# A change to a kernel

A Trainium2 kernel in Tile for eight cores. Each change is traced through the code before it is run; then its result is given, and at the end why.

## The inputs

From the reference program:

~~~python
kernel_name = 'mk_seq_preln_d1_jaxref_r8_eccf03'
~~~

The reference program's inputs, by name, type and shape, before any split over the cores:

~~~text
L0_attn_hidden_states: bfloat16 [1, 1024, 512]
L0_attn_qkv_w: bfloat16 [12288, 512]
L0_attn_out_w: bfloat16 [512, 4096]
L0_attn_gate_w: bfloat16 [4096, 512]
L0_attn_norm_w: bfloat16 [4096]
L0_ffn_W_gate: bfloat16 [512, 8]
L0_ffn_b_gate: bfloat16 [8]
L0_ffn_W_e: bfloat16 [8, 512, 512]
L0_ffn_b_e: bfloat16 [8, 512]
~~~

## The kernel

This version passes the check below.

~~~python
import numpy as np
import ml_dtypes
from concourse import mybir
import concourse.bass as bass
F32 = mybir.dt.float32
BF16 = mybir.dt.bfloat16
F16 = mybir.dt.float16
ACT = mybir.ActivationFunctionType
OP = mybir.AluOpType
ENG = mybir.EngineType
GROUPS = [list(range(8))]
AX = ("core_a", "core_b", "hbm")
H = 4
C = 128
NCH = 8
EPS = 1e-5
PF = 528
def input_shard_spec():
    return {
        "L0_attn_qkv_w": (AX, None),
        "L0_attn_out_w": (None, AX),
        "L0_attn_gate_w": (AX, None),
        "L0_attn_norm_w": (AX,),
    }
def _tables():
    heads = 32
    base = 1.0 / 2.0 ** (8.0 / heads)
    factor = 1.0 - 1 / (32 - 1 + 1e-05) + 1e-05
    slope = (base ** (np.arange(heads) + 1.0)) * factor
    i = np.arange(C)
    diff = i[None, :] - i[:, None]
    mask = np.where(diff[None] >= 0, np.exp(-slope[:, None, None] * np.maximum(diff, 0)[None]), 0.0)
    kdec = np.exp(-slope[:, None] * (C - 1 - i)[None])
    qdec = np.exp(-slope[:, None] * (i + 1)[None])
    bd = np.exp(-slope * C)
    tab = np.zeros((8, 128, H * C + 8), np.float32)
    qd = np.zeros((8, 128, H * C), np.float32)
    for r in range(8):
        hs = slice(r * H, r * H + H)
        tab[r, :, : H * C] = mask[hs].transpose(1, 0, 2).reshape(128, H * C)
        tab[r, :, H * C : H * C + H] = kdec[hs].T
        tab[r, :, H * C + H :] = bd[hs][None]
        qd[r] = qdec[hs].reshape(1, H * C)
    p = np.arange(128)
    selr = np.zeros((128, 2, 2, 16), np.float32)
    for c in range(2):
        selr[:, c, c, :] = p[:, None] % 16 == np.arange(16)[None]
    selr = selr.reshape(128, 2, 32)
    same = (p[:, None] % 32 == np.arange(32)[None]).astype(np.float32)
    cb = np.concatenate(
        [np.eye(128, dtype=np.float32), selr.reshape(128, 64), np.tile(selr, (1, 1, 4)).reshape(128, 256), same,
         np.tile(same, (1, 4)) / 512.0], 1)
    avg = (p[:, None] % 32 == p[None] % 32) / 512.0
    m8 = 0.5 * (np.arange(8)[None] % 4 == (p // 32)[:, None])
    cf = np.concatenate([avg, m8], 1).astype(np.float32)
    return tab, qd.astype(ml_dtypes.bfloat16), cb.astype(ml_dtypes.bfloat16), cf
def kernel(tc, ins, outs):
    nc = tc.nc
    x = ins["L0_attn_hidden_states"]
    qkv_w, out_w = ins["L0_attn_qkv_w"], ins["L0_attn_out_w"]
    gate_w, norm_w = ins["L0_attn_gate_w"], ins["L0_attn_norm_w"]
    w_gate, b_gate = ins["L0_ffn_W_gate"], ins["L0_ffn_b_gate"]
    w_e, b_e = ins["L0_ffn_W_e"], ins["L0_ffn_b_e"]
    out = outs[0]
    tab_np, qd_np, cb_np, cf_np = _tables()
    tab_d = nc.inline_tensor(tab_np, name="dectab")
    qd_d = nc.inline_tensor(qd_np, name="qdectab")
    cb_d = nc.inline_tensor(cb_np, name="cbtab")
    cf_d = nc.inline_tensor(cf_np, name="cftab")
    with (
        tc.sbuf_pool(name="const", bufs=1) as cp,
        tc.sbuf_pool(name="work", bufs=2) as wp,
        tc.psum_pool(name="pp", bufs=2) as pp,
        tc.psum_pool(name="pa", bufs=1) as pa,
    ):
        cb = cp.tile([128, 608], BF16, name="cb")
        ident = cb[:, 0:128]
        selr = cb[:, 128:192].rearrange("p (c m) -> p c m", c=2)
        selr4 = cb[:, 192:448].rearrange("p (c m) -> p c m", c=2)
        same = cb[:, 448:480]
        avgb = cb[:, 480:608]
        cf = cp.tile([128, 136], F32, name="cf")
        avg, m8 = cf[:, 0:128], cf[:, 128:136]
        id16 = cp.tile([128, 128], F16, name="id16")
        xr = x[0].rearrange("(q c p) d -> q p c d", p=128, c=2)
        xt = [cp.tile([128, 2, 512], BF16, name=f"xt{q}") for q in range(4)]
        wqT = cp.tile([128, 4, 1536], BF16, name="wqT")
        wgT = cp.tile([128, 4, 512], BF16, name="wgT")
        own = cp.tile([128, H, 512], BF16, name="own")
        nc.sync.dma_start(out=xt[0][:, 0, :], in_=xr[0][:, 0, :])
        nc.scalar.dma_start(out=xt[0][:, 1, :], in_=xr[0][:, 1, :])
        nc.sync.dma_start(out=cb[:, 0:128], in_=cb_d[:, 0:128])
        pid_pool = nc.gpsimd.partition_id()
        for lo, hi in ((0, 768), (768, 1152), (1152, 1536)):
            nc.sync.dma_start_transpose(out=wqT[:, :, lo:hi], in_=qkv_w[lo:hi, :])
        tab = cp.tile([128, H * C + 8], F32, name="tab")
        nc.sync.dma_start(out=xt[1][:], in_=xr[1])
        nc.sync.dma_start_transpose(out=wgT[:], in_=gate_w[:, :])
        nc.sync.dma_start_transpose(out=own[:], in_=out_w[:, :])
        nw = cp.tile([128, H], BF16, name="nw")
        pid = nc.sync.partition_id()
        qdt = cp.tile([128, H * C], BF16, name="qdt")
        nc.sync.dma_start(out=qdt[:], in_=qd_d[bass.ds(pid, 1), :, :].rearrange("r p f -> (r p) f"))
        nc.sync.dma_start(out=xt[2][:], in_=xr[2])
        nc.sync.dma_start(out=cf[:], in_=cf_d[:, :])
        nc.sync.dma_start(out=cb[:, 128:608], in_=cb_d[:, 128:608])
        we = [cp.tile([128, 4, 512], BF16, name=f"we{e}") for e in range(8)]
        def load_we(lo, hi):
            for e in range(lo, hi):
                nc.sync.dma_start(out=we[e][:], in_=w_e[e].rearrange("(k p) h -> p k h", p=128))
        load_we(0, 5)
        xown = cp.tile([128, 4, 128], BF16, name="xown")
        xo = x[0].rearrange("(q c s t) (j f) -> s c j t q f", q=4, c=2, s=8, t=16, j=4)
        for j in range(4):
            for c in range(2):
                nc.sync.dma_start(
                    out=xown[j * 32 + c * 16 : j * 32 + c * 16 + 16, :, :],
                    in_=xo[bass.ds(pid, 1), c, j, :, :, :].rearrange("s t q f -> (s t) q f"),
                )
        wg = cp.tile([128, 4, 8], BF16, name="wg")
        bg = cp.tile([128, 8], BF16, name="bg")
        be = cp.tile([128, 2, 512], BF16, name="be")
        def load_late():
            nc.vector.memset(wg[:, 0, 0:1], 0.0)
            with nc.allow_non_contiguous_dma(reason="router weights"):
                nc.sync.dma_start(out=wg[:], in_=w_gate[:, :].rearrange("(k p) e -> p k e", p=128))
            nc.sync.dma_start(out=bg[:], in_=b_gate[:].partition_broadcast(128))
            for i in range(4):
                nc.sync.dma_start(out=be[32 * i : 32 * i + 32, :, :],
                                  in_=b_e[:, :].rearrange("(g i) h -> i g h", i=4)[i].partition_broadcast(32))
            nc.sync.dma_start(out=xt[3][:], in_=xr[3])
            load_we(5, 8)
        ones = cp.tile([128, 512], BF16, name="ones")
        nc.vector.memset(ones[:], 1.0)
        mhalf = cp.tile([128, 1], F32, name="mhalf")
        nc.vector.memset(mhalf[:], -0.5)
        nbe = cp.tile([128, 2, 512], BF16, name="nbe")
        sx = cp.tile([128, 4], F32, name="sx")
        mx = cp.tile([128, 4], F32, name="mx")
        warm = cp.tile([128, 8], F32, name="warm")
        nc.scalar.activation(warm[:], ones[:, 0:8], ACT.Silu)
        nc.scalar.copy(id16[:], ident)
        def wT(t, k, h):
            o = h * 128 if t == 3 else (3 * h + t) * 128
            return (wgT if t == 3 else wqT)[:, k, o : o + 128]
        owT = cp.tile([128, H, 512], F16, name="owT")
        xnT = [cp.tile([128, 4, 256], F16, name=f"xnT{q}") for q in range(4)]
        qT, kT, gt, vv = {}, {}, {}, {}
        part2 = [cp.tile([128, 2, PF], BF16, name=f"part{q}") for q in range(3)]
        recv2 = [cp.tile([128, 2, PF], BF16, name=f"recv{q}") for q in range(3)]
        part1 = [cp.tile([128, 512], BF16, name=f"part3{c}") for c in range(2)]
        recv1 = [cp.tile([128, 512], BF16, name=f"recv3{c}") for c in range(2)]
        pst = cp.tile([128, 2, 16], BF16, name="pst")
        rst = cp.tile([128, 2, 16], BF16, name="rst")
        nc.gpsimd.memset(pst[:], 0.0)
        part = [[t[:, c, :] for c in range(2)] for t in part2] + [[t[:] for t in part1]]
        recv = [[t[:, c, :] for c in range(2)] for t in recv2] + [[t[:] for t in recv1]]
        pstat = [[t[:, c, 512:516] for c in range(2)] for t in part2] + [[pst[:, c, 0:4] for c in range(2)]]
        rstat = [[t[:, c, 512:516] for c in range(2)] for t in recv2] + [[rst[:, c, 0:4] for c in range(2)]]
        os32 = cp.tile([128, H], F32, name="os32")
        osum = cp.tile([128, H], F16, name="osum")
        gath = [cp.tile([32, 8, 512], BF16, name=f"gath{q}") for q in range(4)]
        for q in range(4):
            if q < 3:
                nc.gpsimd.memset(part2[q][:, :, 512:PF], 0.0)
        nws = cp.tile([128, H], F32, name="nws")
        flip = [0]
        def evac(dst, src):
            flip[0] ^= 1
            if flip[0]:
                nc.vector.tensor_copy(dst, src)
            else:
                nc.scalar.copy(dst, src)
        def pow_rsqrt(dst):
            nc.gpsimd.tensor_tensor(dst, dst, mhalf[:], OP.pow)
        lnt = {}
        def keep_warm(n, tag="po"):
            ps = pa.tile([128, 512], F32, name=tag)
            for _ in range(n):
                nc.tensor.matmul(ps[:], lhsT=ones[:, 0:128], rhs=ones[:], start=True, stop=True)
        def ln_a(q, c):
            st = wp.tile([128, 6], F32, name="st")
            mv = wp.tile([128, 2], F32, name=f"mv{c}")
            rs = wp.tile([128, 1], F32, name=f"rs{c}")
            nc.vector.bn_stats(st[:], xt[q][:, c, :])
            nc.vector.bn_aggr(mv[:], st[:])
            nc.vector.tensor_scalar(rs[:], mv[:, 1:2], EPS, None, OP.add)
            pow_rsqrt(rs[:])
            lnt[q, c] = mv, rs
        def ln_b(q, c):
            mv, rs = lnt[q, c]
            xn = wp.tile([128, 512], F16, name=f"xn{c}")
            nc.vector.tensor_scalar(xn[:], xt[q][:, c, :], mv[:, 0:1], rs[:], OP.subtract, OP.mult)
            lnt[q, c] = xn
        def tr_x(q, c, pool=pp, tag="proj"):
            ps = pool.tile([128, 4, 128], F16, name=tag)
            for k in range(4):
                nc.tensor.transpose(ps[:, k, :], lnt[q, c][:, k * 128 : (k + 1) * 128], id16[:])
            (nc.scalar.copy if q == 1 and c == 1 else nc.vector.tensor_copy)(xnT[q][:, :, c * 128 : (c + 1) * 128], ps[:])
        def tr_o(i, act):
            if act:
                nc.scalar.activation(owT[:, i, :], own[:, i, :], ACT.Copy, scale=nws[:, i : i + 1],
                                     accum_out=os32[:, i : i + 1])
            else:
                nc.vector.scalar_tensor_tensor(owT[:, i, :], own[:, i, :], nws[:, i : i + 1], ones[:], OP.mult, OP.mult,
                                               accum_out=os32[:, i : i + 1])
        def proj_t(q, t, i):
            ps = pp.tile([128, 2, 256], F32, name="proj")
            for h in range(2):
                for k in range(4):
                    nc.tensor.matmul(
                        ps[:, h, :], lhsT=wT(t, k, 2 * i + h),
                        rhs=xnT[q][:, k, :], start=(k == 0), stop=(k == 3))
            if t == 3:
                if i == 0:
                    gt[q] = wp.tile([128, H, 256], F32, name="gt")
                nc.scalar.activation(gt[q][:, 2 * i : 2 * i + 2, :], ps[:], ACT.Tanh, scale=0.5)
            else:
                d = (qT, kT)[t]
                if i == 0:
                    d[q] = wp.tile([128, H, 256], BF16, name=f"qk{t}")
                nc.scalar.activation(d[q][:, 2 * i : 2 * i + 2, :], ps[:], ACT.Silu)
        def proj_v(q, c):
            ps = pp.tile([128, 512], F32, name="proj")
            for k in range(4):
                nc.tensor.matmul(ps[:], lhsT=xnT[q][:, k, c * 128 : (c + 1) * 128],
                                 rhs=wqT[:, k, :].rearrange("p (h t d) -> p t h d", h=H, t=3)[:, 2], start=(k == 0), stop=(k == 3))
            vv[q, c] = wp.tile([128, 512], BF16, name=f"vv{c}")
            nc.scalar.activation(vv[q, c][:], ps[:], ACT.Silu)
        kvs = {}
        T = {}
        mask = tab[:, 0 : H * C]
        def s1q(c):
            q, o = c // 2, (c % 2) * 128
            qd = T["qd", c] = wp.tile([128, H, 128], BF16, name="qd")
            nc.gpsimd.tensor_tensor(qd[:], qT[q][:, :, o : o + 128], qdt[:].rearrange("p (h i) -> p h i", h=H), OP.mult)
        def s1(c):
            q, o = c // 2, (c % 2) * 128
            sc = pa.tile([128, H, 128], F32, name="sc")
            for h in range(H):
                nc.tensor.matmul(sc[:, h, :], lhsT=kT[q][:, h, o : o + 128], rhs=qT[q][:, h, o : o + 128],
                                 start=True, stop=True)
            scT = wp.tile([128, H, 128], BF16, name="scT")
            nc.vector.tensor_tensor(scT[:].rearrange("p h i -> p (h i)"), sc[:].rearrange("p h i -> p (h i)"), mask, OP.mult)
            T["sc", c] = scT
            if c > 0:
                if c != 1:
                    s1q(c)
            if c < NCH - 1:
                kt = pa.tile([128, H, 128], BF16, name="kt")
                for h in range(H):
                    nc.tensor.transpose(kt[:, h, :], kT[q][:, h, o : o + 128], ident)
                kd = wp.tile([128, H, 128], BF16, name="kd")
                for h in range(H):
                    nc.scalar.mul(kd[:, h, :], kt[:, h, :], tab[:, H * C + h : H * C + h + 1])
                T["kd", c] = kd
        def s2(c):
            if c == NCH - 1:
                return
            v, kd = vv[c // 2, c % 2], T["kd", c]
            pk = pa.tile([128, H, 128], F32, name="pk")
            for h in range(H):
                nc.tensor.matmul(pk[:, h, :], lhsT=kd[:, h, :], rhs=v[:, h * 128 : (h + 1) * 128], start=True, stop=True)
            new = wp.tile([128, H, 128], BF16, name="kv", bufs=3)
            if c == 0:
                nc.vector.tensor_copy(new[:], pk[:])
            else:
                nc.vector.tensor_tensor(new[:], pk[:], T["od", c][:], OP.add)
            kvs[c + 1] = new
            if c + 1 < NCH - 1:
                od = wp.tile([128, H, 128], F32, name="od")
                nc.gpsimd.tensor_tensor(
                    od[:], new[:], tab[:, H * C + H : H * C + 2 * H].unsqueeze(2).to_broadcast([128, H, 128]), OP.mult)
                T["od", c + 1] = od
        def s3(c):
            q, o = c // 2, (c % 2) * 128
            v, scT, old = vv[q, c % 2], T["sc", c], kvs.get(c)
            n = 2 if c == NCH - 1 else H
            ats = [pa.tile([128, n, 128], F32, name=t) for t in ("at", "sc")[: H // n]]
            for h in range(H):
                at = ats[h // n][:, h % n, :]
                nc.tensor.matmul(at, lhsT=v[:, h * 128 : (h + 1) * 128], rhs=scT[:, h, :],
                                 start=True, stop=(old is None))
                if old is not None:
                    nc.tensor.matmul(at, lhsT=old[:, h, :], rhs=T["qd", c][:, h, :], start=False, stop=True)
            g = wp.tile([128, H, 128], BF16, name="g")
            sq = wp.tile([128, H, 128], BF16, name="sq")
            def gate(i):
                hs = slice(i * n, i * n + n)
                nc.vector.scalar_tensor_tensor(g[:, hs, :], gt[q][:, hs, o : o + 128], 1.0, ats[i][:], OP.add, OP.mult)
            def square(i):
                nc.scalar.activation(sq[:, i * n : i * n + n, :], ats[i][:], ACT.Square)
            if len(ats) == 1:
                gate(0)
                square(0)
            else:
                gate(0)
                square(1)
                gate(1)
                square(0)
            T["g", c], T["sq", c] = g, sq
        def s4s(c):
            g, sq, p = T["g", c], T["sq", c], pstat[c // 2][c % 2]
            ss = pa.tile([128, 2], F32, name="sm")
            for h in range(H):
                nc.tensor.matmul(ss[:, 0:1], lhsT=sq[:, h, :], rhs=ones[:, 0:1], start=(h == 0), stop=(h == H - 1))
            for h in range(H):
                nc.tensor.matmul(ss[:, 1:2], lhsT=g[:, h, :], rhs=osum[:, h : h + 1], start=(h == 0), stop=(h == H - 1))
            nc.vector.tensor_copy(p[:, 0:2], ss[:])
            nc.vector.tensor_tensor(p[:, 2:4], ss[:], p[:, 0:2], OP.subtract)
        def s4(c):
            q = c // 2
            g, p = T["g", c], part[q][c % 2]
            halves = (("po", 0, 512),) if c < NCH - 1 else (("po", 0, 256), ("pk", 256, 256))
            for tag, o, n in halves:
                po = pa.tile([128, 512], F32, name=tag)
                for h in range(H):
                    nc.tensor.matmul(po[:, 0:n], lhsT=g[:, h, :], rhs=owT[:, h, o : o + n], start=(h == 0), stop=(h == H - 1))
                if o == 0:
                    nc.scalar.copy(p[:, 0:n], po[:, 0:n])
                else:
                    nc.vector.tensor_copy(p[:, o : o + n], po[:, 0:n])
        def send(q, c=None):
            if c == 2:
                dst, src, sem, pat = rst, pst, cc.sems[9], "R (S t) c f -> S (R t) c f"
            elif c is None:
                dst, src, sem, pat = recv2[q], part2[q], cc.sems[q], "R (S t) c f -> S (R t) c f"
            else:
                dst, src, sem, pat = recv1[c], part1[c], cc.sems[3 + 5 * c], "R (S t) f -> S (R t) f"
            inc = cc.remote_dma_broadcast_einops(dst[:], src[:], remote_sem=sem, rearrange=pat, sizes={"t": 16})
            cc.wait_inc(sem, inc, acquire=[dst[:]])
        def m1s(q):
            if ("m1p", q) not in T:
                T["m1p", q] = pa.tile([128, 132], F32, name="sm")
            st = T["m1p", q][:, 128:130]
            for c in range(2):
                for i in range(2):
                    nc.tensor.matmul(st, lhsT=selr4[:, c, :], rhs=rstat[q][c][:, 2 * i : 2 * i + 2],
                                     start=(c + i == 0), stop=(c + i == 2))
            sv = wp.tile([128, 1], F32, name="sv")
            nc.vector.tensor_scalar(sv[:], st[:, 0:1], 4096.0 * EPS, None, OP.add)
            pow_rsqrt(sv[:])
            T["sv", q] = sv
        def m1t(q):
            mn = wp.tile([128, 1], F32, name="mn")
            nc.vector.scalar_tensor_tensor(mn[:], T["m1p", q][:, 129:130], T["sv", q][:], mx[:, q : q + 1], OP.mult, OP.add)
            xm = T["xm", q] = wp.tile([128, 128], F32, name="xm")
            nc.vector.tensor_scalar(xm[:], xown[:, q, :], mn[:], None, OP.subtract)
        def m1a(q, tag=None):
            r = recv[q]
            if tag is None:
                T["m1p", q] = pa.tile([128, 132], F32, name="sm")
            o2 = T["o2", q] = pa.tile([128, 128], F32, name=tag)[:] if tag else T["m1p", q][:, 0:128]
            for c in range(2):
                for j in range(4):
                    nc.tensor.matmul(o2[32 * j : 32 * j + 32, :], lhsT=selr[:, c, :], rhs=r[c][:, j * 128 : (j + 1) * 128],
                                     start=(c == 0), stop=(c == 1), tile_position=(0, 32 * j))
        def m1b(q):
            o2, sv = T["o2", q], T["sv", q]
            yc = T["yn", q] = wp.tile([128, 128], F16, name="yc")
            nc.vector.scalar_tensor_tensor(yc[:], o2, sv[:], T["xm", q][:], OP.mult, OP.add)
            y2 = wp.tile([128, 128], BF16, name="y2")
            vs = T["vs", q] = wp.tile([128, 1], BF16, name="vs")
            with nc.allow_low_precision(reason="operand of a bf16 matmul"):
                nc.scalar.activation(y2[:], yc[:], ACT.Square, accum_out=vs[:])
        def m1y(q):
            y = T["y", q] = wp.tile([128, 128], F32, name="y", bufs=3)
            nc.vector.scalar_tensor_tensor(y[:], T["o2", q], T["sv", q][:], xown[:, q, :], OP.mult, OP.add)
        def m2(q):
            vp = pa.tile([128, 1], F32, name="sm")
            nc.tensor.matmul(vp[:], lhsT=avgb, rhs=T["vs", q][:], start=True, stop=True)
            vr = wp.tile([128, 1], F32, name="vr", bufs=3)
            nc.vector.tensor_scalar(vr[:], vp[:], EPS, None, OP.add)
            pow_rsqrt(vr[:])
            T["vr", q] = vr
        def m3(q):
            pt = pa.tile([128, 128], F16, name="kt")
            nc.tensor.transpose(pt[:], T["yn", q][:], id16[:])
            ynT = wp.tile([128, 4, 32], F16, name="ynT")
            nc.vector.tensor_copy(ynT[:].rearrange("p j t -> p (j t)"), pt[:])
            T["ynT", q] = ynT
        def m4(q, g, ks=(0, 1, 2, 3), tags=None):
            ynT = T["ynT", q]
            if ks[0] == 0:
                if tags is None:
                    T["z", q, g] = [pp.tile([128, 512], F32, name="proj")[:]]
                else:
                    T["z", q, g] = [pa.tile([128, 512], F32, name=t)[:, 0 : 512 // len(tags)] for t in tags]
            zs = T["z", q, g]
            n = 512 // len(zs)
            for j, z in enumerate(zs):
                for k in ks:
                    for i in range(4):
                        nc.tensor.matmul(z[32 * i : 32 * i + 32, :], lhsT=ynT[:, k, :],
                                         rhs=we[4 * g + i][:, k, j * n : (j + 1) * n],
                                         start=(k == 0), stop=(k == 3), tile_position=(0, 32 * i))
        def m4s(q, g=0):
            z = T["z", q, g][0]
            n = z.shape[-1]
            zr = T["zr", q, g] = wp.tile([128, 512], BF16, name="zr")
            nc.scalar.mul(zr[:, 0:n], z, T["vr", q][:])
        def m4r(q, g):
            r = wp.tile([128, 512], BF16, name=f"r{g}")
            if g == 0 and ("zr", q, g) not in T:
                m4s(q)
            zs = T["z", q, g]
            n = 512 // len(zs)
            for j, z in enumerate(zs):
                js = slice(j * n, j * n + n)
                if j == 0 and ("zr", q, g) in T:
                    nc.vector.tensor_tensor(r[:, js], T["zr", q, g][:, js], nbe[:, g, js], OP.max)
                else:
                    nc.vector.scalar_tensor_tensor(r[:, js], z, T["vr", q][:], nbe[:, g, js], OP.mult, OP.max)
            T["r", q, g] = r
        def m5(q, tag="sm", mid=None):
            lg = pa.tile([128, 8], F32, name=tag)
            ynT = T["ynT", q]
            for k in range(4):
                for i in range(4):
                    nc.tensor.matmul(lg[32 * i : 32 * i + 32, :], lhsT=ynT[:, k, :], rhs=wg[:, k, :],
                                     start=(k == 0), stop=(k == 3), tile_position=(0, 32 * i))
            ls = wp.tile([128, 8], F32, name="ls")
            nc.vector.scalar_tensor_tensor(ls[:], lg[:], T["vr", q][:], bg[:], OP.mult, OP.add)
            lg = ls
            top = wp.tile([128, 8], F32, name="top")
            nc.vector.max(top[:], lg[:])
            ew = wp.tile([128, 8], F32, name="ew")
            nc.vector.scalar_tensor_tensor(ew[:], lg[:], top[:, 1:2], m8, OP.is_ge, OP.mult)
            if mid:
                mid()
            w2 = wp.tile([128, 2], F32, name="w2")
            nc.vector.reduce_sum(w2[:], ew[:].rearrange("p (g e) -> p g e", g=2), axis=mybir.AxisListType.X)
            T["w2", q] = w2
        def m5w(q):
            w2 = T["w2", q]
            selw = wp.tile([128, 2, 32], BF16, name="selw")
            for g in range(2):
                nc.scalar.mul(selw[:, g, :], same, w2[:, g : g + 1])
            T["selw", q] = selw
        def m6(q):
            selw = T["selw", q]
            mo = pa.tile([128, 128], F32, name="po")
            for n, (g, t) in enumerate(((0, be[:, 0, :]), (1, be[:, 1, :]), (0, T["r", q, 0][:]), (1, T["r", q, 1][:]))):
                for j in range(4):
                    nc.tensor.matmul(mo[32 * j : 32 * j + 32, :], lhsT=selw[:, g, :], rhs=t[:, j * 128 : (j + 1) * 128],
                                     start=(n == 0), stop=(n == 3), tile_position=(0, 32 * j))
            yo = wp.tile([128, 128], BF16, name="yo")
            nc.vector.tensor_tensor(yo[:], mo[:], T["y", q][:], OP.add)
            inc = cc.remote_dma_broadcast_einops(
                gath[q][:], yo[:], remote_sem=cc.sems[4 + q], repeat="R (j p) f -> S p R (j f)", sizes={"p": 32})
            cc.wait_inc(cc.sems[4 + q], inc, acquire=[gath[q][:]])
            o_r = out[0].rearrange("(q c r t) d -> q c t r d", q=4, c=2, r=8)
            for c in range(2):
                (nc.sync, nc.scalar if q == 3 else nc.sync)[c].dma_start(out=o_r[q, c], in_=gath[q][c * 16 : (c + 1) * 16, :, :])
        def m4f(q):
            for g in range(2):
                m4(q, g)
                m4r(q, g)
        with tc.manual_schedule(engines={ENG.PE, ENG.Activation, ENG.DVE, ENG.Pool}):
            keep_warm(10)
            ln_a(0, 0)
            ln_a(0, 1)
            ln_b(0, 0)
            ln_b(0, 1)
            nc.gpsimd.tensor_copy(tab[:, 0:8], lnt[0, 0][:, 0:8])
            nc.gpsimd.dma_start(out=tab[:], in_=tab_d[bass.ds(pid_pool, 1), :, :].rearrange("r p f -> (r p) f"))
            with nc.allow_non_contiguous_dma(reason="512 norm weights"):
                nc.gpsimd.dma_start(out=nw[:], in_=norm_w[:].rearrange("(h d) -> d h", d=128))
            tr_x(0, 0, pa, "kt")
            tr_x(0, 1, pa, "at")
            ps = pp.tile([128, 2, 256], F32, name="proj")
            for c in range(2):
                cs = slice(c * 128, c * 128 + 128)
                for h in range(2):
                    for k in range(4):
                        nc.tensor.matmul(ps[:, h, cs], lhsT=wT(1, k, h), rhs=xnT[0][:, k, cs], start=(k == 0), stop=(k == 3))
            kT[0] = wp.tile([128, H, 256], BF16, name="qk1")
            nc.scalar.activation(kT[0][:, 0:2, :], ps[:], ACT.Silu)
            proj_t(0, 0, 0)
            kq = [pp.tile([128, 2, 256], F32, name="proj") for _ in range(2)]
            for h in range(2):
                for t in (1, 0):
                    for k in range(4):
                        nc.tensor.matmul(kq[t][:, h, :], lhsT=wT(t, k, 2 + h), rhs=xnT[0][:, k, :], start=(k == 0), stop=(k == 3))
            nc.scalar.activation(kT[0][:, 2:4, :], kq[1][:], ACT.Silu)
            nc.scalar.activation(qT[0][:, 2:4, :], kq[0][:], ACT.Silu)
            proj_v(0, 0)
            ln_a(1, 0)
            ln_a(1, 1)
            s1(0)
            proj_v(0, 1)
            ln_b(1, 0)
            ln_b(1, 1)
            s2(0)
            s1(1)
            tr_x(1, 0, pa, "po")
            tr_x(1, 1, pa, "at")
            s1q(1)
            proj_t(0, 3, 0)
            nc.vector.tensor_scalar(nws[:], nw[:], 0.5 * 64.0, None, OP.mult)
            tr_o(2, False)
            proj_t(0, 3, 1)
            s2(1)
            tr_o(3, False)
            tr_o(0, True)
            tr_o(1, True)
            nc.vector.tensor_scalar(osum[:], os32[:], 1.0 / 512.0, None, OP.mult)
            s3(0)
            proj_t(1, 1, 0)
            s4(0)
            s4s(0)
            s3(1)
            proj_t(1, 1, 1)
            s4(1)
            s4s(1)
            load_late()
            with tc.collective(replica_groups=GROUPS, shared_outs=[t[:] for t in recv2 + recv1 + [rst] + gath], sems=10) as cc:
                send(0)
                ln_a(2, 0)
                ln_a(2, 1)
                proj_t(1, 0, 0)
                proj_t(1, 0, 1)
                proj_v(1, 0)
                for q in range(1, 4):
                    a, b, n, p = 2 * q, 2 * q + 1, q + 1, q - 1
                    s1(a)
                    if q < 3:
                        proj_v(q, 1)
                    else:
                        proj_t(q, 3, 0)
                    if q > 1:
                        m5(q - 2)
                        m5w(q - 2)
                    s2(a)
                    s1(b)
                    if q == 1:
                        nc.vector.reduce_sum(sx[:], xown[:], axis=mybir.AxisListType.X)
                        xp = pa.tile([128, 4], F32, name="sm")
                        nc.tensor.matmul(xp[:], lhsT=avg, rhs=sx[:], start=True, stop=True)
                        nc.vector.tensor_copy(mx[:], xp[:])
                    if q < 3:
                        ln_b(n, 0)
                        ln_b(n, 1)
                        proj_t(q, 3, 0)
                    if q == 2:
                        m6(0)
                    m1a(p)
                    m1s(p)
                    proj_t(q, 3, 1)
                    if q < 3:
                        tr_x(n, 0, pa, "kt")
                        tr_x(n, 1, pa, "po")
                    s2(b)
                    s3(a)
                    if q < 3:
                        proj_t(n, 1, 0)
                    else:
                        proj_v(q, 1)
                    if q > 0:
                        m1t(p)
                        m1b(p)
                        m1y(p)
                    s4(a)
                    s4s(a)
                    if q == 3:
                        send(3, 0)
                    s3(b)
                    if q > 0:
                        m2(p)
                        m3(p)
                    if q < 3:
                        proj_t(n, 1, 1)
                    else:
                        m4(1, 0, (0, 1))
                    if q < 3:
                        s4(b)
                        s4s(b)
                        send(q)
                    else:
                        s4s(b)
                        send(3, 2)
                        s4(b)
                        send(3, 1)
                    if q == 1:
                        nc.gpsimd.tensor_scalar(nbe[:], be[:], -1.0, None, OP.mult)
                    if q == 1:
                        ln_a(3, 0)
                        ln_a(3, 1)
                    if q < 3:
                        proj_t(n, 0, 0)
                        proj_t(n, 0, 1)
                        if q == 1:
                            m4f(0)
                        proj_v(n, 0)
                m4(1, 0, (2, 3))
                m4s(1)
                m5(2, "sc")
                m4(1, 1, (0, 1))
                m1s(3)
                m4(1, 1, (2, 3))
                m4s(1, 1)
                m5w(2)
                m4r(1, 0)
                m1t(3)
                m4(2, 0, (0, 1), tags=("pk",))
                m4r(1, 1)
                m1a(3, "at")
                m1b(3)
                m4(2, 0, (2, 3))
                m3(3)
                m4s(2)
                m4(2, 1, (0, 1))
                m2(3)
                m4(2, 1, (2, 3))
                m4s(2, 1)
                m6(1)
                m4r(2, 0)
                m5(3)
                m4(3, 0)
                m4r(2, 1)
                m5w(3)
                m4s(3)
                m4(3, 1, tags=("sc", "pk"))
                m6(2)
                m1y(3)
                m4s(3, 1)
                m4r(3, 0)
                m4r(3, 1)
                m6(3)
~~~

## The check

Each version is built for the chip and then run in the instruction-level simulator with its race detector on. The run must end, and the outputs must be finite and agree with the reference within bounds. A version can fail by a data race, a semaphore race, a deadlock, NaN or inf, wrong values, a read of memory that it has not written, or a refusal by the build. The simulator fills memory that was never written with NaN and refuses most reads of bytes that still belong to an earlier tile. Tile gives a tile its slot at its first write; tiles of one tag take their slots in the order in which the code first writes them, while other ready work may be reordered; a deadlock over slots is found when the kernel is built.

## Change 1, to the kernel above

~~~diff
--- before.py
+++ after.py
@@ -477,7 +477,7 @@
             kT[0] = wp.tile([128, H, 256], BF16, name="qk1")
             nc.scalar.activation(kT[0][:, 0:2, :], ps[:], ACT.Silu)
             proj_t(0, 0, 0)
-            kq = [pp.tile([128, 2, 256], F32, name="proj") for _ in range(2)]
+            kq = [pa.tile([128, 2, 256], F32, name=t) for t in ("pk", "sc")]
             for h in range(2):
                 for t in (1, 0):
                     for k in range(4):
@@ -485,6 +485,7 @@
             nc.scalar.activation(kT[0][:, 2:4, :], kq[1][:], ACT.Silu)
             nc.scalar.activation(qT[0][:, 2:4, :], kq[0][:], ACT.Silu)
             proj_v(0, 0)
+            nc.vector.tensor_scalar(nws[:], nw[:], 0.5 * 64.0, None, OP.mult)
             ln_a(1, 0)
             ln_a(1, 1)
             s1(0)
@@ -496,16 +497,15 @@
             tr_x(1, 0, pa, "po")
             tr_x(1, 1, pa, "at")
             s1q(1)
+            tr_o(0, True)
+            tr_o(2, False)
+            tr_o(3, False)
             proj_t(0, 3, 0)
-            nc.vector.tensor_scalar(nws[:], nw[:], 0.5 * 64.0, None, OP.mult)
-            tr_o(2, False)
             proj_t(0, 3, 1)
             s2(1)
-            tr_o(3, False)
-            tr_o(0, True)
             tr_o(1, True)
+            s3(0)
             nc.vector.tensor_scalar(osum[:], os32[:], 1.0 / 512.0, None, OP.mult)
-            s3(0)
             proj_t(1, 1, 0)
             s4(0)
             s4s(0)
@@ -533,11 +533,6 @@
                         m5w(q - 2)
                     s2(a)
                     s1(b)
-                    if q == 1:
-                        nc.vector.reduce_sum(sx[:], xown[:], axis=mybir.AxisListType.X)
-                        xp = pa.tile([128, 4], F32, name="sm")
-                        nc.tensor.matmul(xp[:], lhsT=avg, rhs=sx[:], start=True, stop=True)
-                        nc.vector.tensor_copy(mx[:], xp[:])
                     if q < 3:
                         ln_b(n, 0)
                         ln_b(n, 1)
@@ -546,6 +541,11 @@
                         m6(0)
                     m1a(p)
                     m1s(p)
+                    if q == 1:
+                        nc.vector.reduce_sum(sx[:], xown[:], axis=mybir.AxisListType.X)
+                        xp = pa.tile([128, 4], F32, name="sm")
+                        nc.tensor.matmul(xp[:], lhsT=avg, rhs=sx[:], start=True, stop=True)
+                        nc.vector.tensor_copy(mx[:], xp[:])
                     proj_t(q, 3, 1)
                     if q < 3:
                         tr_x(n, 0, pa, "kt")
~~~

### Trace

1. Hunks in order.
 - Hunk 1: `kq` moves from two `pp` "proj" slots to `pa` tags "pk" and "sc", shape [128,2,256] F32.
 - Hunk 2: the `nws` scaling on VectorE moves up, to just after `proj_v(0, 0)`.
 - Hunk 3: `tr_o(0, True)`, `tr_o(2, False)` and `tr_o(3, False)` move ahead of `proj_t(0, 3, 0)`; the `osum` scaling moves after `s3(0)`.
 - Hunks 4 and 5: in the q == 1 trip, the block writing `sx`, `xp` (tag "sm") and `mx` moves from before `ln_b(n, 0)` to after `m1a(p)` and `m1s(p)`.

2. Hunk 1, space and order. Two rows of 256 fp32 values are 2048 bytes, exactly one bank. Tags in `pa` are po, kt, at, sc, pk and sm, one slot each; with two "proj" slots that makes 8 banks, so nothing grows. The interleaved groups start and stop in turn: each k loop runs 0 to 3 on one tile before the next, so no open group is cleared by another's start in its bank.

3. Hunk 1, slots. Does `s1(0)` or `s2(0)` need a slot that is still held? `kq[1]` ("sc") is last read by `nc.scalar.activation(kT[0][:, 2:4, :], kq[1][:], ACT.Silu)`, and `kq[0]` ("pk") by the following activation. Both are traced before `s1(0)` writes "sc" and `s2(0)` writes "pk". Those activations depend only on earlier matmuls, so the slots come free.

4. Hunk 2. `nws` reads `nw`, which the gpsimd DMA writes, traced above at `nc.gpsimd.dma_start(out=nw[:], ...)`. The writer precedes the read, and Tile supplies the wait. That DMA depends on nothing later on VectorE.

5. Hunk 3. `tr_o` reads `nws` and `own`, both written earlier, and `ones` from its memset. The four `os32` columns come from `tr_o` 0, 2, 3 and then `tr_o(1, True)`, all traced before `nc.vector.tensor_scalar(osum[:], os32[:], ...)`. First use of `osum` is in `s4s(0)`, after that line. `s3(0)` touches neither. `owT` is complete before `s4(0)`. Order holds.

6. Hunks 4 and 5, ready operands. `sx` sums `xown`, loaded by the sync DMAs; `avg` is in `cf`, loaded earlier. `mx` is first read in `m1t(0)`, still after the new place. Operand order therefore holds.

7. Hunks 4 and 5, slot of "sm". What holds that slot when `xp` is first written? At q = 1, p = 0, `m1a(0)` has tag None and runs `T["m1p", q] = pa.tile([128, 132], F32, name="sm")`, with `bufs=1`. Its matmuls write columns 0 to 127 and `m1s(0)` writes columns 128 and 129. Then `xp = pa.tile([128, 4], F32, name="sm")` asks for the same single slot at its matmul. In the old order `xp` was finished, its copy into `mx` done, before `m1a(0)` wrote.

8. Is the `m1p` tile dead by then? It is not. `m1t(0)` reads `T["m1p", q][:, 129:130]`, `m1b(0)` reads `T["o2", 0]`, which is `T["m1p", 0][:, 0:128]`, and `m1y(0)` reads the same. All three are traced later, after `s2(b)`, `s3(a)` and `proj_t(n, 1, 0)`. The slot is released only after all these accessors.

9. Follow the wait. The `xp` matmul on TensorE waits for `m1t(0)`, `m1b(0)` and `m1y(0)`. `m1t(0)` reads `mx[:, q : q + 1]`, and `mx` is written by `nc.vector.tensor_copy(mx[:], xp[:])`, which reads the result of that matmul. This is a cycle through data and the slot: matmul → copy → `m1t(0)` → release → matmul. No reordering removes it. The manual schedule also keeps TensorE and VectorE in written order, which adds a second cycle through the queues.

10. Could "sm" have a second slot, or `xp` a tag of its own? `pa` is opened with `bufs=1`, and no `bufs` is given on these tiles. Separate slots for each call would overrun the eight banks of step 2, so the name does act as the shared tag.

11. Weighing: hunks 1 to 3 close by the activations that free "sc" and "pk" and by the order of `osum` before `s4s(0)`. The moved `xp` block waits for a slot whose last readers need its own result, on every schedule. The forecast is a deadlock over slots, found when the kernel is built.

Verdict before the run: it deadlocks (chance of passing: 2 in 100).

### Result

The version deadlocked.

~~~text
concourse.bass_interp.DeadlockException: Deadlock detected!
Tile sm_641 (needed by I-642, InstMatmult from kernel.py::547) is waiting for a slot of tag 'sm' (without tag= or offset=, a tile's tag is its name) of pool 'pa' (bufs=1); all of that tag's slots are held by sm_624.
If the tiles on a line above must be live at the same time, raise bufs= for their tag or give some of them another tag.
Core 0, ins I-643, InstTensorCopy from kernel.py::548 deadlocked waiting for instruction I-642, InstMatmult from kernel.py::547 to complete in instruction I-643
Core 0, ins I-645, InstMatmult from kernel.py::211 deadlocked waiting for instruction I-642, InstMatmult from kernel.py::547 to start in instruction I-645
Core 0, ins I-646, InstMatmult from kernel.py::211 deadlocked waiting for instruction I-645, InstMatmult from kernel.py::211 to start in instruction I-646
Core 0, ins I-647, InstMatmult from kernel.py::211 deadlocked waiting for instruction I-646, InstMatmult from kernel.py::211 to start in instruction I-647
Core 0, ins I-651, InstMatmult from kernel.py::211 deadlocked waiting for instruction I-650, InstMatmult from kernels/tile
~~~

## Trying a fix

Steps 7 to 9 found it: sm_641 is `xp`, its matmul I-642 (line 547) waits for sm_624, the `m1p` tile, and its copy I-643 (line 548) waits for I-642. The message is cut. `xp` needs a slot free there; "at" is idle between `s3(1)` and `s3(2)`.

~~~diff
--- before.py
+++ after.py
@@ -544,5 +544,5 @@
                     if q == 1:
                         nc.vector.reduce_sum(sx[:], xown[:], axis=mybir.AxisListType.X)
-                        xp = pa.tile([128, 4], F32, name="sm")
+                        xp = pa.tile([128, 4], F32, name="at")
                         nc.tensor.matmul(xp[:], lhsT=avg, rhs=sx[:], start=True, stop=True)
                         nc.vector.tensor_copy(mx[:], xp[:])
~~~

The gate and square of `s3(1)` are queued before the moved block, so "at" frees without `mx`. The copy into `mx` then precedes `m1t(0)`, and `s3(2)` takes "at" only after that copy. The tag already holds a full bank, so PSUM stays at eight. The remaining risk is a fault in hunks 1 to 3 that the deadlock hid, but their slots and operands close in written order. Chance of passing: 94 in 100.

The patched version passed the check.

The run confirms that with `xp` in the idle "at" slot the loop is gone and all five hunks pass together; no run tested one hunk alone, and the patched version was not run on a chip. The patch cures the fault for the check and gives up no hunk. Its one added order is that `s3(2)` writes "at" only after the copy into `mx`.

## Why change 1 failed

The rule comes from the message and Tile's slot allocation: with one slot to a tag, a later tile's first write waits until all accessors of the tile holding the slot are done. Before the change, `xp` was the earlier of the two tiles. Its only reader was the copy into `mx`, which needs nothing from `m1a(0)`, so the slot came free first.

On a chip. The build stops while the instructions are being ordered, so no program exists and nothing reaches a chip.

The trace in hindsight. The forecast was right, and steps 7 to 9 decided it. The count in step 2, six `pa` tags and two "proj" slots making 8 banks, agrees with the code, and each `kq` tile is 512 fp32 values per partition, or 2048 bytes.

Step 10 weighs a second "sm" slot or a new tag. The patched version needs neither, because it borrows a tag that `pa` already has and that is idle at that point.

The pass of the patched version, which keeps hunks 1 to 3, bears out steps 3 to 5 for the simulator. No second fault was named.

To carry over. When a block that allocates a PSUM tile is moved past another allocation of the same tag with `bufs=1`, list the later reads and writes of the tile then holding the slot and check that none needs a result of the moved tile or queues behind an instruction that waits for that tile.
